# A change to a kernel

A Trainium2 kernel in raw Bass. Each change is traced through the code before it is run; then its result is given, and at the end why.

## The inputs

The reference program's inputs, by name, type and shape:

~~~text
L0_attn_hidden_states: float32 [1, 2048, 128]
L0_attn_w_attn: float32 [128, 384]
L0_attn_b_attn: float32 [384]
L0_attn_w_proj: float32 [128, 128]
L0_attn_b_proj: float32 [128]
L0_ffn_w_gate: float32 [352, 128]
L0_ffn_w_up: float32 [352, 128]
L0_ffn_w_down: float32 [128, 352]
~~~

## The kernel

This version passes the check below. Parts that the changes do not touch are left out, as marked.

~~~python
from contextlib import ExitStack
import concourse.bass as bass
from concourse import mybir
F32 = mybir.dt.float32
BF16 = mybir.dt.bfloat16
I32 = mybir.dt.int32
ALU = mybir.AluOpType
ACT = mybir.ActivationFunctionType
AX_X = mybir.AxisListType.X
P = 128
S, D = 2048, 128
NT = S // P
NH = 16
HD = D // NH
SCALE = float(HD) ** -0.5
GQ = 512
NG = S // GQ
TPG = GQ // P
NQ = NH // 4
PARTS = 3
ROWS = PARTS * PARTS * HD
ROWS_PAD = 96
MROW = ROWS_PAD
K_MAX, K_ST = ROWS_PAD, P
F = 352
BLK = 16
FCH = [(0, 128), (128, 128), (256, 96)]
XW = S + 6 * P + F
NB = XW // BLK
WHALF = (XW - S) // 2
W_PIECES = [2, 3]
X_PIECES = [0, 1, 4, 5]
PIECES = {n: (S + WHALF * k, WHALF) for k, n in enumerate(W_PIECES)}
PIECES.update({n: (S - GQ * (k + 1), GQ) for k, n in enumerate(X_PIECES)})
VC = HD + 1
SLOTS = 8
BANKS = 7
OUT_BANK = 7
WARM = 30
NEG = -1e30
EPS = 1e-5
BELOW_TIE = 1.0 - 3 * 2.0 ** -23
EXPONENT = 0x7F800000
ROUND = 1.5 * 2.0 ** 22
CHUNKS = [3, 2, 1, 0]
GROUPS = [3, 2, 0, 1]
TILES = [TPG * g + a for g in GROUPS for a in range(TPG)]
FIRST_LEAD = 74
SOON, SOON_MORE = 32, 24
FFN_AT, FFN_GAP = 150, 118
CHUNK_AT = [0, 0, 2, 60]
FP4_RANK = 6.5
STATS_RANK = 1
STATS_AFTER = [("DVE", ("rest", 1, 1))]
SCALE_RANK = 1
CHUNK_NORM = 1
BY_POOL = 1
SILU_STAGES, FP4_STAGES = 8, 6
MAX_AHEAD, EXP_AHEAD, VEC_AHEAD = 3, 2, 3
POOL_QUEUE, LAST_QUEUE = 3800, 1500
MROWS = 3
FILL = 200
SEEN = 60
PV_SWITCH = 310
ROWS_COPY, ROWS_ISSUE = 560, 620
PE_COL, PE_DRAIN = 1 / 2.4, 165
ACT_COL, ACT_START, ACT_DRAIN = 0.834, 50, 120
VEC_COL, VEC_START, VEC_DRAIN = 1.042, 64, 88
POOL_COL, POOL_START = 2.04, 220
DMA_ROWS, DMA_LATE_ROWS, DMA_HEADS, DMA_CHUNK = 6000, 4500, 8000, 17000
ROWS_BY_ACT, OUT_SLACK = 5, 3000
def plan():
    units = [(g, hq) for g in GROUPS for hq in range(NQ)]
    steps = [(u, b) for u, (g, _) in enumerate(units) for b in reversed(range(TPG * g, NT))]
    blocks = [min(b - TPG * units[u][0] + 1, TPG) for u, b in steps]
    first_step = {u: min(s for s, (v, _) in enumerate(steps) if v == u) for u in range(len(units))}
    last_step = {u: max(s for s, (v, _) in enumerate(steps) if v == u) for u in range(len(units))}
    unit_work = [4 * sum(blocks[first_step[u]:last_step[u] + 1]) for u in range(len(units))]
    total = sum(unit_work)
    queues = {e: {} for e in ("PE", "ACT", "DVE", "POOL")}
    def add(engine, item, took, drain, needs, at=0, rank=2):
        queues[engine].setdefault(item[0], []).append((item, took, drain, needs, at, rank))
    def pe(item, columns, needs, **more):
        add("PE", item, columns * PE_COL + 15, PE_DRAIN, needs, **more)
    def act(item, columns, needs, n=1, **more):
        add("ACT", item, n * (ACT_START + ACT_COL * columns), ACT_DRAIN, needs, **more)
    def vec(item, columns, needs, **more):
        add("DVE", item, VEC_START + VEC_COL * columns, VEC_DRAIN, needs, **more)
    def pool(item, took, needs, **more):
        add("POOL", item, took, 0, needs, **more)
    add("DVE", ("inv",), 700, 100, [], rank=0)
    add("DVE", ("kfill", 0), 3300, 100, [], rank=0)
    add("ACT", ("qzero", 0), 2700, 200, [], rank=0)
    pool(("consts",), 11000, [], rank=0)
    for ci in range(NG):
        at = CHUNK_AT[ci]
        first = [("ACT", ("sel", 1, 3))]
        add("DVE", ("stats", ci), 1450, 100, [("DMA", ("x", ci))] + (STATS_AFTER if ci else []), rank=STATS_RANK)
        if ci in (0, NG - 1):
            add("ACT", ("sqrt", ci), 200, 100, [("DVE", ("stats", ci))], rank=0)
        rooted = ("ACT", ("sqrt", 0 if ci == 0 else NG - 1))
        if ci < BY_POOL:
            add("DVE", ("scale", ci), 2800, 100, [rooted], at=at, rank=1 if ci < 2 else 3)
        else:
            add("DVE", ("scale", ci), 700, 100, [rooted], at=at if CHUNK_NORM else 0, rank=SCALE_RANK)
            pool(("scale", ci), 2600, [("DVE", ("scale", ci))], rank=1)
        pe(("xnT", ci), 8 * P, [("DVE" if ci < BY_POOL else "POOL", ("scale", ci))], rank=1)
        act(("xnT", ci), GQ, [("PE", ("xnT", ci))], rank=1)
        for t in range(2):
            pe(("qk", ci, t), 4 * GQ, [("ACT", ("xnT", ci))], rank=1)
            act(("qf", ci, t), GQ * 1.2, [("PE", ("qk", ci, t))] + ([("DMA", ("parts", ci - 1, t))] + first if ci else []),
                n=2 if ci else 1, rank=1)
            if ci == 0:
                vec(("rest", t, 0), GQ, [("ACT", ("qf", ci, t))], rank=0)
                vec(("rest", t, 1), GQ, [("ACT", ("p2", ci, t))], rank=0)
            else:
                pool(("split", 2 * ci + t, 0), 1300, [("ACT", ("qf", ci, t))], rank=0)
                pool(("split", 2 * ci + t, 1), 1300, [("ACT", ("p2", ci, t))], rank=0)
            act(("p2", ci, t), GQ, [("DVE", ("rest", t, 0)) if ci == 0 else ("POOL", ("split", 2 * ci + t, 0))], rank=1)
        pe(("v", ci), 4 * GQ, [("ACT", ("xnT", ci))] + first, rank=3)
        act(("v", ci), P, [("PE", ("v", ci))], n=4, rank=3)
        if ci:
            add("ACT", ("kfill", ci), 3500, 200, first, at=at, rank=4)
            if ci == 1:
                add("ACT", ("qzero", 1), 3500, 200, first, at=at, rank=4)
    for k in range(FILL):
        pe(("warm", k), 2 * P, [("POOL", ("consts",))], rank=9)
    for h in range(4):
        for t in range(2):
            pe(("sel", t, h), PARTS * GQ, [("DVE", ("rest", t, 1)), ("POOL", ("consts",))], rank=1)
        vec(("sel", 0, h), GQ, [("PE", ("sel", 0, h))], rank=0)
        act(("sel", 1, h), GQ * 1.2, [("PE", ("sel", 1, h))], rank=0)
    for k in range(NG):
        pe(("dist", k), 4 * GQ, [("DMA", ("hankel",)), ("POOL", ("consts",))] + first, rank=4)
        act(("dist", k), GQ, [("PE", ("dist", k))], rank=3)
    for n in range(len(PIECES)):
        at_first = [("PE", ("xnT", X_PIECES.index(n))) if n in X_PIECES else ("DMA", ("weights",))]
        for k in range(3):
            vec(("fp4", n, k), (GQ, 64, 150)[k], [("DVE", ("fp4", n, k - 1))] if k else at_first, rank=FP4_RANK)
        pool(("unit", n), 1345, [("DVE", ("fp4", n, 2))], rank=2)
        act(("below", n), GQ, [("POOL", ("unit", n))], rank=3)
        vec(("fp4", n, 4), GQ, [("ACT", ("below", n))] + ([("POOL", ("fp4", n - 1, 1))] if n else []), rank=FP4_RANK)
        act(("floor4", n), GQ, [("DVE", ("fp4", n, 4))], n=2, rank=3)
        for k in range(3):
            pool(("fp4", n, k), (1345, 1345, 1015)[k], [("POOL", ("fp4", n, k - 1)) if k else ("ACT", ("floor4", n))], rank=1)
    for m in range(3):
        pe(("wT", m), 6 * P, [("POOL", ("fp4", W_PIECES[1], 2))], rank=3)
        act(("wT", m), F, [("PE", ("wT", m))], rank=2)
    for k in range(NG):
        pe(("xqT", k), 8 * P, [("POOL", ("fp4", X_PIECES[k], 2)), ("PE", ("v", k)), ("PE", ("qk", k, 1))], rank=3)
        act(("xqT", k), GQ, [("PE", ("xqT", k))], rank=2)
    for u, (g, hq) in enumerate(units):
        for a in range(TPG):
            for j in range(4):
                for c in range(g, NG):
                    n = GQ - P * a if c == g else GQ
                    item = ("max", u, a, j, c)
                    h = 4 * hq + j
                    if g == GROUPS[0]:
                        needs = [("DVE", ("sel", 0, h)), ("ACT", ("sel", 1, h))] if hq == 0 else [
                            ("DMA", ("heads", 0 if hq == 1 else 1))]
                    else:
                        needs = [("DMA", ("q", u // NQ)), ("DMA", ("k", CHUNKS.index(c)))]
                    if u >= 2:
                        needs.append(("DVE", ("parts", u - 2, 1)))
                    pe(item, n + (P if c == g else 0), needs, rank=6)
                    vec(item, n, [("PE", item)], rank=6)
        for k in range(2):
            needs = [("DVE", item)] + ([("POOL", ("minor", u - 2))] if k == 0 and u >= 2 else
                                       [("PE", ("rows", u - 2))] if k and u >= 2 else [])
            vec(("parts", u, k), 64, needs, rank=0)
        pool(("minor", u), 740, [("DVE", ("parts", u, 1))], rank=0)
        pe(("rows", u), 6 * P, [("POOL", ("minor", u))], rank=0)
        add("ACT", ("rows", u), ROWS_COPY + (PARTS * ROWS_ISSUE if u < ROWS_BY_ACT else 0), 0,
            [("PE", ("rows", u))] + ([("DMA", ("rows", u - MROWS))] if u >= MROWS else []), rank=0)
    for e in range(4 * len(steps)):
        s = e // 4
        u, b = steps[s]
        n = P * blocks[s]
        needs = [("DMA", ("rows", u))]
        if units[u][0] == GROUPS[0]:
            needs += [("ACT", ("dist", NG - 1))] if e == 0 else []
        pe(("st", e), n + (P if b < TPG * units[u][0] + TPG else 0), needs, rank=6)
        act(("st", e), n, [("PE", ("st", e))], rank=5)
    for s, (u, b) in enumerate(steps):
        needs = [("any", ("weigh", 4 * s + j)) for j in range(4)] + [("ACT", ("v", CHUNKS.index(b // TPG)))]
        if s == first_step[u] and u:
            needs.append(("ACT", ("evac", u - 1)))
        if s == 0 and FILL:
            needs.append(("PE", ("warm", FILL - 1)))
        pe(("pv", s), 4 * P * blocks[s] + PV_SWITCH, needs, rank=5)
        if s == last_step[u]:
            g, hq = units[u]
            act(("evac", u), GQ, [("PE", ("pv", s))] + ([("DVE", ("norm", u - 2))] if u >= 2 else []), rank=0)
            pe(("close", u), 8 * P, [("ACT", ("evac", u))], rank=2)
            vec(("norm", u), GQ, [("PE", ("close", u))] + ([("PE", ("turn", u // NQ - 1))] if hq == 0 and u else [])
                + ([("PE", ("wT", 2))] if u == 0 else []), rank=0)
            if hq == NQ - 1:
                gi = u // NQ
                pe(("turn", gi), 8 * P, [("DVE", ("norm", u))], rank=2)
                act(("turn", gi), GQ, [("PE", ("turn", gi))] + ([("PE", ("project", gi - 1))] if gi else []), rank=2)
                pe(("project", gi), 4 * GQ, [("ACT", ("turn", gi))], rank=2)
                vec(("add", gi), GQ, [("PE", ("project", gi))], rank=1)
    for i in range(NT):
        at = FFN_AT + FFN_GAP * i
        needs = [("ACT", ("wT", 2)), ("ACT", ("xqT", NG - 1))] + ([("ACT", ("hT", i - 1))] if i else [])
# ... lines 207 to 225 left out
    def lead_at(work):
        for (x0, y0), (x1, y1) in zip(corners, corners[1:]):
            if work <= x1:
                return y0 + (y1 - y0) * (work - x0) / (x1 - x0)
        return total
# ... lines 231 to 243 left out
    def released(o):
# ... lines 245 to 251 left out
        if kind == "qk":
            by = ("DVE", ("rest", o[2], 0)) if o[1] == 0 else ("ACT", ("qf",) + o[1:])
        if kind == "st":
            if o[1] // 2 not in pair_vec:
# ... lines 256 to 258 left out
    def free_banks(now):
        return [b for b in range(BANKS) if holder[b] is None or (released(holder[b]) or 1e12) <= now]
    def ready(engine, head, now):
        item, _, _, needs, at, _ = head
        if work["st"] < at:
            return None
        last = 0.0
        for e, o in needs:
            when = seen.get((weighed_by.get(o[1]) if e == "any" else e, o))
            if when is None:
                return None
            last = max(last, when)
        return last
# ... lines 272 to 296 left out
    def take(engine, head, now):
# ... lines 298 to 300 left out
        if engine == "PE" and kind not in ("pv", "hT", "down", "warm"):
            for o in [("gate", item[1]), ("up", item[1])] if kind == "gu" else [item]:
                b = min(free_banks(now), key=lambda k: (released(holder[k]) if holder[k] else 0, k))
                bank_of[o], prior[o], holder[b] = b, holder[b], o
        if engine == "PE" and kind in ("max", "st"):
# ... lines 306 to 335 left out
        if kind == "rows" and engine == "ACT":
            seen[("DMA", item)] = end + (DMA_ROWS if item[1] < ROWS_BY_ACT else DMA_LATE_ROWS)
            if item[1] >= ROWS_BY_ACT:
                late.append((end, item))
        if item == ("rest", 1, 1):
            for part in range(2):
                seen[("DMA", ("heads", part))] = end + DMA_HEADS * (1 + part)
# ... lines 343 to 365 left out
    while True:
        busy = [e for e in queues if any(left[e].get(k, 0) < len(q) for k, q in queues[e].items())]
        if not busy:
            break
        engine = min(busy, key=lambda e: clock[e])
        now = clock[engine]
        best, soonest = None, None
# ... lines 373 to 399 left out
def build(nc, x, w_attn, b_attn, w_proj, b_proj, w_gate, w_up, w_down, out):
# ... lines 401 to 405 left out
    def before(o, kind):
        return sum(1 for p in orders["DVE"][:orders["DVE"].index(o)] if p[0] == kind)
    def weighed(n, vec):
        return sum(1 for v in pair_vec[:n] if v == vec)
    def heads_weighed(n):
        return sum(1 for e in range(n) if pair_vec[e // 2])
    def parts_of(u):
        g, hq = units[u]
        return g, hq, len(range(g, NG))
    with ExitStack() as ctx:
        def sb(name, shape, dt):
            return ctx.enter_context(nc.sbuf_tensor(name, shape, dt))
        def sem(name):
            return ctx.enter_context(nc.semaphore(name))
        psum = ctx.enter_context(nc.psum_tensor("psum", [P, 8, 512], F32))
# ... lines 421 to 461 left out
        sel = ring_flat[:, 4096:4096 + 2 * PARTS * 256].bitcast(BF16).rearrange(
            "p (t i j r) -> p t i j r", t=2, i=PARTS, j=4)
        qpart = sb("qpart", [P, 2, PARTS, GQ], BF16)
        mxp = sb("mxp", [P, 2, TPG * 4, NG], F32)
        mneg = sb("mneg", [P, 2, TPG, 4], F32)
        mres = sb("mres", [P, 2, TPG, 4], F32)
        mpart = sb("mpart", [P, 2, TPG, PARTS, 4], BF16)
        mrow = sb("mrow", [4 * PARTS, MROWS, GQ], BF16)
        inv_dram = nc.dram_tensor("inv_dram", [P * (S // P + 1)], F32, kind="Internal").ap()
        parts_dram = nc.dram_tensor("parts_dram", [2, NG, PARTS, HD, NH, GQ], BF16, kind="Internal").ap()
        x_loaded = [sem(f"x_loaded{c}") for c in range(NG)]
        wa_loaded = sem("wa_loaded")
        w_loaded = sem("w_loaded")
        zeroed = sem("zeroed")
        hankel_loaded = sem("hankel_loaded")
        dist_psum = sem("dist_psum")
        dist_ready = sem("dist_ready")
        pool_seq = sem("pool_seq")
        consts_ready = sem("consts_ready")
        iota_ready = sem("iota_ready")
        inv_ready = sem("inv_ready")
        inv_stored = sem("inv_stored")
        vec_seq = sem("vec_seq")
        var_ready = sem("var_ready")
        std_ready = sem("std_ready")
        xn_ready = sem("xn_ready")
        rstd_ready = sem("rstd_ready")
        centred = sem("centred")
        xn_pool = sem("xn_pool")
        xnT_psum = sem("xnT_psum")
        xnT_ready = sem("xnT_ready")
        qk_psum = sem("qk_psum")
        v_psum = sem("v_psum")
        v_ready = sem("v_ready")
        sel_ready = sem("sel_ready")
        sel_psum = sem("sel_psum")
        sel_k_ready = sem("sel_k_ready")
        sel_q_ready = sem("sel_q_ready")
        krow_seq = sem("krow_seq")
        rounds_ready = sem("rounds_ready")
        krow_ready = sem("krow_ready")
        k_filled_vec = sem("k_filled_vec")
        k_filled_act = sem("k_filled_act")
        q_zeroed = sem("q_zeroed")
        part1_ready = sem("part1_ready")
        copy_ready = sem("copy_ready")
        rest1_vec = sem("rest1_vec")
        rest1_pool = sem("rest1_pool")
        part2_ready = sem("part2_ready")
        part3_vec = sem("part3_vec")
        part3_pool = sem("part3_pool")
        fp4_most = sem("fp4_most")
        fp4_scale_ready = sem("fp4_scale_ready")
        fp4_inverse = sem("fp4_inverse")
        unit_ready = sem("unit_ready")
        below_ready = sem("below_ready")
        fp4_exponent = sem("fp4_exponent")
        floor4_seq = sem("floor4_seq")
        late_loaded = sem("late_loaded")
        heads_loaded = [sem(f"heads_loaded{i}") for i in range(2)]
        bn_seq = sem("bn_seq")
        parts_stored = [sem(f"parts_stored{n}") for n in range(2 * NG)]
        vones_ready = sem("vones_ready")
        kop_loaded = [sem(f"kop_loaded{c}") for c in range(NG)]
        qop_loaded = [sem(f"qop_loaded{c}") for c in range(NG)]
        round_ready = sem("round_ready")
        xwq_ready = sem("xwq_ready")
        fp4_seq = sem("fp4_seq")
        xqT_psum = sem("xqT_psum")
        xqT_ready = sem("xqT_ready")
        wT_psum = sem("wT_psum")
        wT_ready = sem("wT_ready")
        gu_psum = sem("gu_psum")
        up_copied = sem("up_copied")
        curve_seq = sem("curve_seq")
        curve_ready = sem("curve_ready")
        fround_ready = sem("fround_ready")
        floor_seq = sem("floor_seq")
        silu_seq = sem("silu_seq")
        mneg_ready = sem("mneg_ready")
        parts_seq = sem("parts_seq")
        hq_seq = sem("hq_seq")
        hq_ready = sem("hq_ready")
        hT_psum = sem("hT_psum")
        hones_ready = sem("hones_ready")
        hT_ready = sem("hT_ready")
        down_psum = sem("down_psum")
        down_used = sem("down_used")
        scores_psum = sem("scores_psum")
        max_used = sem("max_used")
        mparts_ready = sem("mparts_ready")
        mT_psum = sem("mT_psum")
        mT_ready = sem("mT_ready")
        mrow_loaded = [sem(f"mrow_loaded{i}") for i in range(MROWS)]
        st_psum = sem("st_psum")
        exp_done = sem("exp_done")
        weighed_vec = sem("weighed_vec")
        weighed_pool = sem("weighed_pool")
        pv_done = sem("pv_done")
        o_ready = sem("o_ready")
        oT_psum = sem("oT_psum")
        att_ready = sem("att_ready")
        attT_psum = sem("attT_psum")
        attT_ready = sem("attT_ready")
        proj_psum = sem("proj_psum")
        fin_ready = sem("fin_ready")
        stored = sem("stored")
        block = ctx.enter_context(nc.Block())
        def head(e):
            u, b = steps[e // 4]
            d = b - TPG * units[u][0]
            return u, b, d, P * min(d + 1, TPG)
        def bank(*o):
            return psum[:, bank_of[o], :]
        def gate_of(i):
            return bank("gate", i)[:, 0:F]
        def famax_of(i):
            return bank("gate", i)[:, F:F + F // BLK]
        def down_of(i):
            return bank("gate", i)[:, 0:D]
        x_t = x[0].rearrange("(t p) d -> p t d", p=P)
        out_t = out[0].rearrange("(t p) d -> p t d", p=P)
        N_W = 6
        first_keys = slice(GQ * CHUNKS[0], GQ * (CHUNKS[0] + 1))
        def rest(t):
            return qc[t][:]
        def load_k(sp, c, h0, h1, signal):
            for i in range(PARTS):
                r = PARTS * HD * i
                sp.dma_start(kop[r:r + PARTS * HD, h0:h1, GQ * c:GQ * (c + 1)],
                             parts_dram[1, c, :, :, h0:h1].rearrange("j d h n -> (j d) h n")).then_inc(signal, 16)
        def load_q(sp, gi, h0, h1, signal):
            for i in range(PARTS):
                r = PARTS * HD * i
                part_i = parts_dram[0, GROUPS[gi], i:i + 1, :, h0:h1].rearrange("i d h n -> i d (h n)")
                sp.dma_start(qop[r:r + PARTS * HD, gi % 2, h0:h1, :].rearrange("p h n -> p (h n)"),
                             part_i.to_broadcast([PARTS, HD, (h1 - h0) * GQ])).then_inc(signal, 16)
        def load_rows(queue, u):
            hq = parts_of(u)[1]
            for i in range(PARTS):
                queue.dma_start(qop[MROW + i:MROW + i + 1, u // NQ % 2, 4 * hq:4 * hq + 4, :],
                                mrow[4 * i:4 * i + 4, u % MROWS, :]).then_inc(mrow_loaded[u % MROWS], 16)
        def slot(p):
            return ring[:, p % SLOTS]
        def weights(d, n):
            return dist[:, S - P - P * d:S - P - P * d + n]
        @block.sync
        def _(sp):
            for c in CHUNKS:
                sp.dma_start(xin[:, TPG * c:TPG * (c + 1), :], x_t[:, TPG * c:TPG * (c + 1), :]
                             ).then_inc(x_loaded[c], 16)
            sp.wait_ge(inv_ready, 1)
            sp.dma_start(inv_dram.rearrange("(p n) -> p n", p=P), invd[:]).then_inc(inv_stored, 16)
            sp.wait_ge(inv_stored, 16)
            sp.dma_start(hankel, bass.AP(inv_dram.tensor, 0, [[1, P], [1, S]])).then_inc(hankel_loaded, 16)
            for ci, c in enumerate(CHUNKS):
                h0 = 4 if ci == 0 else 0
                for i in range(PARTS):
                    for t in range(2):
                        n = 2 * ci + t
                        if i < 2:
                            sp.wait_ge((part1_ready, part2_ready)[i], n + 1)
                        elif ci == 0:
                            sp.wait_ge(part3_vec, t + 1)
                        else:
                            sp.wait_ge(part3_pool, n - 1)
                        sp.dma_start(parts_dram[t, c, i, :, h0:].rearrange("d h n -> h d n"),
                                     qpart[HD * h0:, t, i]).then_inc(parts_stored[n], 16)
                sp.wait_ge(parts_stored[2 * ci], 16 * PARTS)
                sp.wait_ge(parts_stored[2 * ci + 1], 16 * PARTS)
                if ci == 0:
                    sp.wait_ge(k_filled_vec, 1)
                    sp.wait_ge(q_zeroed, 1)
                    for part, (h0, h1) in enumerate(((4, 8), (8, NH))):
                        load_q(sp, 0, h0, h1, heads_loaded[part])
                        load_k(sp, c, h0, h1, heads_loaded[part])
                    sp.wait_ge(zeroed, 1)
                    for m, w in enumerate((w_gate, w_up)):
                        o = S + 3 * P * m
                        sp.dma_start(xw[:, o:o + 2 * P].rearrange("p (t k) -> p t k", t=2),
                                     w[0:2 * P, :].rearrange("(t p) k -> p t k", p=P)).then_inc(w_loaded, 16)
                        sp.dma_start(xw[0:F - 2 * P, o + 2 * P:o + 3 * P], w[2 * P:F, :]).then_inc(w_loaded, 16)
                    sp.dma_start(xw[:, S + 6 * P:XW], w_down).then_inc(w_loaded, 16)
                    sp.dma_start(wp[:], w_proj).then_inc(w_loaded, 16)
                    sp.dma_start(bv[:], b_attn[2 * D:3 * D].rearrange("(p o) -> p o", o=1)).then_inc(late_loaded, 16)
                    sp.dma_start(wdT[F - 2 * P:F - 2 * P + 1, 2], b_proj.rearrange("(a n) -> a n", a=1)).then_inc(late_loaded, 16)
                else:
                    sp.wait_ge(k_filled_act, ci)
                    load_k(sp, c, 0, NH, kop_loaded[c])
                    if c == GROUPS[1]:
                        sp.wait_ge(q_zeroed, 2)
                        load_q(sp, 1, 0, NH, qop_loaded[c])
            for o in orders["SP"]:
                if o[0] == "q":
                    gi = o[1]
                    last = (NQ * (gi - 2) + NQ - 1, TPG * GROUPS[gi - 2])
                    sp.wait_ge(st_psum, 4 * step_no[last] + 4)
                    load_q(sp, gi, 0, NH, qop_loaded[GROUPS[gi]])
                if o[0] == "rows":
                    sp.wait_ge(mT_ready, o[1] + 1)
                    load_rows(sp, o[1])
                if o[0] == "out":
                    gi, g = o[1], GROUPS[o[1]]
                    sp.wait_ge(fin_ready, gi + 1)
                    sp.wait_ge(down_used, TPG * (gi + 1))
                    sp.dma_start(out_t[:, TPG * g:TPG * (g + 1), :],
                                 xin[:, TPG * g:TPG * (g + 1), :]).then_inc(stored, 16)
            sp.wait_ge(stored, 16 * NG)
        @block.gpsimd
        def _(pool):
            g_ = nc.gpsimd
            g_.iota(invd[:].bitcast(I32), pattern=[[-1, S // P + 1]], base=S,
                    channel_multiplier=-(S // P + 1)).then_inc(iota_ready, 1)
            g_.memset(krow[:], 1.0).then_inc(krow_seq, 1)
            g_.memset(krow2[:], 1.0019378662109375).then_inc(krow_seq, 1)
            g_.memset(rounds[:, 0:1], -ROUND).then_inc(rounds_ready, 1)
            g_.memset(rounds[:, 1:2], ROUND).then_inc(rounds_ready, 1)
            g_.memset(sel.rearrange("p t i j r -> p (t i j r)").bitcast(F32), 0.0).then_inc(pool_seq, 1)
            for n, k in enumerate((krow2, krow)):
                pool.wait_ge(krow_seq, 2 + n)
                g_.affine_select(out=k[:], in_=k[:], compare_op=ALU.is_ge, fill=0.0, base=-MROW,
                                 pattern=[[0, 1]], channel_multiplier=1).then_inc(krow_seq, 1)
                pool.wait_ge(krow_seq, 3 + n)
                g_.affine_select(out=k[:], in_=k[:], compare_op=ALU.is_ge, fill=0.0, base=MROW + PARTS - 1,
                                 pattern=[[0, 1]], channel_multiplier=-1).then_inc(krow_ready, 1)
            g_.memset(identf[:], 0.0).then_inc(pool_seq, 1)
            g_.memset(identb[:], 0.0).then_inc(pool_seq, 1)
            pool.wait_ge(pool_seq, 3)
            for m in (identf, identb):
                g_.affine_select(out=m[:], in_=m[:], compare_op=ALU.not_equal, fill=1.0, base=0,
                                 pattern=[[-1, P]], channel_multiplier=1).then_inc(consts_ready, 1)
            pool.wait_ge(consts_ready, 2)
            for i in range(PARTS):
                for j in range(4):
                    d8 = identb[:, HD * j:HD * (j + 1)].rearrange("p (o d) -> p o d", o=1).to_broadcast([P, PARTS, HD])
                    of_q = sel[:, 0, i, j, 24 * i:24 * i + 24].rearrange("p (k d) -> p k d", d=HD)
                    of_k = sel[:, 1, i, j, 0:72].rearrange("p (k e) -> p k e", e=24)[:, :, HD * i:HD * (i + 1)]
                    g_.tensor_copy(of_q, d8).then_inc(sel_ready, 1)
                    g_.tensor_copy(of_k, d8).then_inc(sel_ready, 1)
            g_.memset(xw[:, S:S + 6 * P], 0.0).then_inc(zeroed, 1)
            g_.memset(tri_q[:], 0.0).then_inc(pool_seq, 1)
            g_.memset(tri_k[:], 0.0).then_inc(pool_seq, 1)
            g_.memset(flip[:], 0.0).then_inc(pool_seq, 1)
            g_.memset(mxp[:].rearrange("p a b c -> p (a b c)"), NEG).then_inc(pool_seq, 1)
            pool.wait_ge(pool_seq, 7)
            g_.affine_select(out=flip[:], in_=flip[:], compare_op=ALU.not_equal, fill=1.0, base=1 - P,
                             pattern=[[1, P]], channel_multiplier=1).then_inc(consts_ready, 1)
            g_.affine_select(out=tri_q[:], in_=tri_q[:], compare_op=ALU.is_ge, fill=NEG, base=0,
                             pattern=[[1, P]], channel_multiplier=-1).then_inc(consts_ready, 1)
            g_.affine_select(out=tri_k[:], in_=tri_k[:], compare_op=ALU.is_ge, fill=NEG, base=0,
                             pattern=[[-1, P]], channel_multiplier=1).then_inc(consts_ready, 1)
            heads = vaug[:, :, 0:VC * NH].rearrange("p t (h e) -> p t h e", e=VC)
            g_.memset(heads[:, :, :, HD:VC], 1.0).then_inc(vones_ready, 1)
            g_.memset(vaug[:, :, VC * NH:], 1.0).then_inc(vones_ready, 1)
            for o in orders["POOL"]:
                if o[0] == "scale":
                    tiles = slice(TPG * CHUNKS[o[1]], TPG * (CHUNKS[o[1]] + 1))
                    n = o[1] - BY_POOL
                    xn = xw[:, 0:S].rearrange("p (t d) -> p t d", d=D)[:, tiles]
                    pool.wait_ge(rstd_ready, n + 1)
                    g_.tensor_tensor(xn, xin[:, tiles], moments[:, tiles, 0:1].to_broadcast([P, TPG, D]),
                                     ALU.subtract).then_inc(centred, 1)
                    pool.wait_ge(centred, n + 1)
                    g_.tensor_tensor(xn, xn, st1[:, 0, tiles].rearrange("p (t o) -> p t o", o=1).to_broadcast(
                        [P, TPG, D]), ALU.mult).then_inc(xn_pool, 1)
                if o[0] == "split":
                    _, n, k = o
                    t = n % 2
                    if k == 0:
                        pool.wait_ge(part1_ready, n + 1)
                        pool.wait_ge(copy_ready, n - 1)
                        g_.tensor_tensor(rest(t), rest(t), qpart[:, t, 0], ALU.subtract).then_inc(rest1_pool, 1)
                    else:
                        pool.wait_ge(part2_ready, n + 1)
                        g_.tensor_tensor(qpart[:, t, 2], rest(t), qpart[:, t, 1], ALU.subtract).then_inc(part3_pool, 1)
                if o[0] == "unit":
                    n = o[1]
                    x0, w = PIECES[n]
                    blocks = xw[:, x0:x0 + w].rearrange("p (a b) -> p a b", b=BLK)
                    pool.wait_ge(fp4_inverse, n + 1)
                    g_.tensor_tensor(blocks, blocks, amax[:, x0 // BLK:(x0 + w) // BLK].rearrange(
                        "p (a o) -> p a o", o=1).to_broadcast([P, w // BLK, BLK]), ALU.mult).then_inc(unit_ready, 1)
                if o[0] == "fp4":
                    _, n, k = o
                    x0, w = PIECES[n]
                    v, c = xw[:, x0:x0 + w], qx[:, 0:w]
                    if k == 0:
                        pool.wait_ge(round_ready, n + 1)
                        g_.tensor_tensor(v, v, c, ALU.add).then_inc(fp4_seq, 1)
                    if k == 1:
                        pool.wait_ge(fp4_seq, 2 * n + 1)
                        g_.tensor_tensor(v, v, c, ALU.subtract).then_inc(fp4_seq, 1)
                    if k == 2:
                        pool.wait_ge(fp4_seq, 2 * n + 2)
                        blocks = v.rearrange("p (a b) -> p a b", b=BLK)
                        g_.tensor_tensor(blocks, blocks, sc[:, x0 // BLK:(x0 + w) // BLK].rearrange(
                            "p (a o) -> p a o", o=1).to_broadcast([P, w // BLK, BLK]), ALU.mult).then_inc(xwq_ready, 1)
                        if n == len(PIECES) - 1:
                            pool.wait_ge(xwq_ready, n + 1)
                            g_.memset(hT[F - 2 * P:F - 2 * P + 1, :, 2], 1.0).then_inc(hones_ready, 1)
                            pool.wait_ge(hones_ready, 1)
                if o[0] == "weigh":
                    p = o[1] // 2
                    _, _, d, n = head(o[1])
                    if weighed(p, False) == 0:
                        pool.wait_ge(dist_ready, NG)
                    pool.wait_ge(exp_done, 2 * p + 2)
                    both = weights(d, n).rearrange("p (o n) -> p o n", o=1).to_broadcast([P, 2, n])
                    g_.tensor_tensor(slot(p)[:, :, 0:n], slot(p)[:, :, 0:n], both, ALU.mult).then_inc(weighed_pool, 1)
                if o[0] == "minor":
                    u = o[1]
                    s = u % 2
                    pool.wait_ge(mneg_ready, 2 * u + 2)
                    g_.tensor_tensor(mres[:, s], mneg[:, s], mpart[:, s, :, 0], ALU.subtract).then_inc(parts_seq, 1)
                    pool.wait_ge(parts_seq, 2 * u + 1)
                    g_.tensor_copy(mpart[:, s, :, 1], mres[:, s]).then_inc(parts_seq, 1)
                    pool.wait_ge(parts_seq, 2 * u + 2)
                    g_.tensor_tensor(mpart[:, s, :, 2], mres[:, s], mpart[:, s, :, 1],
# ... lines 780 to 792 left out
        def _(act):
# ... lines 794 to 797 left out
            def constant(out, heads, which):
                a, b = krow2[:], out.bitcast(F32)
                source = a.rearrange("p (a b) -> p a b", b=1).to_broadcast([P, heads, GQ // 2])
                return a_.activation(b, source, ACT.Identity, scale=0.0, bias=a if which == "k" else 0.0)
            for o in orders["ACT"]:
                if o[0] == "qzero":
                    act.wait_ge(krow_ready, 1)
                    h0 = 4 if o[1] == 0 else 0
                    constant(qop[:, o[1], h0:], NH - h0, "q").then_inc(q_zeroed, 1)
                if o[0] == "kfill":
                    c = CHUNKS[o[1]]
# ... lines 809 to 818 left out
                if o[0] == "qf":
# ... lines 820 to 824 left out
                    if ci >= 1:
                        act.wait_ge(parts_stored[n - 2], 16 * PARTS)
                    if ci == 1:
                        act.wait_ge(sel_psum, len(sel_no))
                        act.wait_ge(part3_vec, t + 1)
                    a_.activation(qpart[:, t, 0], bank("qk", ci, t), ACT.Identity,
                                  bias=bqk[:, t:t + 1]).then_inc(part1_ready, 1)
                    if ci >= 2:
                        act.wait_ge(part3_pool, n - 3)
                    if ci >= 1:
                        a_.activation(rest(t), bank("qk", ci, t), ACT.Identity,
                                      bias=bqk[:, t:t + 1]).then_inc(copy_ready, 1)
                if o[0] == "p2":
# ... lines 838 to 840 left out
                    else:
                        act.wait_ge(rest1_pool, 2 * ci + t - 1)
                    a_.activation(qpart[:, t, 1], rest(t), ACT.Identity).then_inc(part2_ready, 1)
                if o[0] == "sel":
                    h = o[2]
# ... lines 846 to 849 left out
                if o[0] == "v":
# ... lines 851 to 853 left out
                    for a in range(TPG):
                        ins = a_.activation(
                            vaug[:, TPG * c + a, 0:VC * NH].rearrange("p (h e) -> p h e", e=VC)[:, :, 0:HD],
                            bank(*o)[:, P * a:P * (a + 1)].rearrange("p (h d) -> p h d", d=HD), ACT.Identity)
                    ins.then_inc(v_ready, 1)
                if o[0] == "dist":
# ... lines 860 to 876 left out
                if o[0] == "below":
                    n = o[1]
                    v = xw[:, PIECES[n][0]:PIECES[n][0] + PIECES[n][1]]
                    act.wait_ge(unit_ready, n + 1)
                    a_.activation(v, v, ACT.Identity, scale=BELOW_TIE).then_inc(below_ready, 1)
                if o[0] == "floor4":
                    n = o[1]
# ... lines 884 to 886 left out
                    act.wait_ge(fp4_exponent, n + 1)
                    a_.activation(c, c, ACT.Relu, scale=ROUND, bias=rounds[:, 0:1]).then_inc(floor4_seq, 1)
                    act.wait_ge(floor4_seq, n + 1)
                    a_.activation(c, c, ACT.Identity, bias=rounds[:, 1:2]).then_inc(round_ready, 1)
# ... lines 891 to 898 left out
                if o[0] == "curve":
                    i = o[1]
                    a_.activation(fbuf[:, 2], gate_of(i), ACT.Abs).then_inc(curve_seq, 1)
                    a_.activation(fbuf[:, 3], gate_of(i), ACT.Relu, scale=-1.0).then_inc(curve_seq, 1)
                    act.wait_ge(curve_seq, 2 * i + 1)
                    a_.activation(fbuf[:, 2], fbuf[:, 2], ACT.Tanh, scale=0.5).then_inc(curve_ready, 1)
                    act.wait_ge(curve_seq, 2 * i + 2)
                    a_.activation(fbuf[:, 3], fbuf[:, 3], ACT.Exp, scale=-1.0).then_inc(curve_ready, 1)
                if o[0] == "floor":
                    i = o[1]
                    if i == 0:
                        act.wait_ge(rounds_ready, 2)
                    act.wait_ge(silu_seq, SILU_STAGES * (i + 1))
                    a_.activation(fbuf[:, 1], gate_of(i), ACT.Relu, scale=ROUND, bias=rounds[:, 0:1]).then_inc(floor_seq, 1)
                    act.wait_ge(floor_seq, i + 1)
                    a_.activation(fbuf[:, 1], fbuf[:, 1], ACT.Identity, bias=rounds[:, 1:2]).then_inc(fround_ready, 1)
# ... lines 915 to 924 left out
                if o[0] == "st":
# ... lines 926 to 936 left out
                    a_.activation(scores if pair_vec[p] else slot(p)[:, e % 2, 0:n], scores,
                                  ACT.Exp, scale=SCALE).then_inc(exp_done, 1)
                if o[0] == "rows":
                    u = o[1]
# ... lines 941 to 963 left out
        def _(vec):
            v_ = nc.vector
            count = [0]
            def seq(ins):
                count[0] += 1
                ins.then_inc(vec_seq, 1)
                vec.wait_ge(vec_seq, count[0])
            def spread(ap, n, k):
                return ap.rearrange("p (a o) -> p a o", o=1).to_broadcast([P, n, k])
            xn = xw[:, 0:S].rearrange("p (t d) -> p t d", d=D)
            def tiles_of(ci):
                return range(TPG * CHUNKS[ci], TPG * CHUNKS[ci] + TPG)
            def row_stats(ci):
                tiles = tiles_of(ci)
                vec.wait_ge(x_loaded[CHUNKS[ci]], 16)
                for t in tiles:
                    v_.bn_stats(stats[:, t % TPG], xin[:, t]).then_inc(bn_seq, 1)
                for a, t in enumerate(tiles):
                    vec.wait_ge(bn_seq, 8 * ci + a + 1)
                    v_.bn_aggr(moments[:, t], stats[:, t % TPG]).then_inc(bn_seq, 1)
                vec.wait_ge(bn_seq, 8 * ci + 8)
                v_.tensor_scalar(st1[:, 2, tiles[0]:tiles[0] + TPG], moments[:, tiles[0]:tiles[0] + TPG, 1],
                                 0.25, 0.25 * EPS, ALU.mult, ALU.add).then_inc(var_ready, 1)
# ... lines 987 to 1001 left out
            def inverse_list():
                vec.wait_ge(iota_ready, 1)
                seq(v_.tensor_copy(invd[:], invd[:].bitcast(I32)))
                seq(v_.tensor_scalar(invd[:], invd[:], 1.0, None, ALU.max))
                v_.reciprocal(invd[:], invd[:]).then_inc(inv_ready, 1)
# ... lines 1007 to 1030 left out
            for o in orders["DVE"]:
# ... lines 1032 to 1037 left out
                if o[0] == "stats":
                    row_stats(o[1])
                if o[0] == "scale":
                    row_scale(o[1])
                if o[0] == "rest":
                    _, t, k = o
                    if k == 0:
                        vec.wait_ge(part1_ready, t + 1)
                        v_.scalar_tensor_tensor(out=rest(t), in0=bank("qk", 0, t), scalar=bqk[:, t:t + 1],
                                                in1=qpart[:, t, 0], op0=ALU.add,
                                                op1=ALU.subtract).then_inc(rest1_vec, 1)
                    else:
                        vec.wait_ge(part2_ready, t + 1)
                        v_.tensor_tensor(qpart[:, t, 2], rest(t), qpart[:, t, 1], ALU.subtract).then_inc(part3_vec, 1)
                if o[0] == "sel":
                    vec.wait_ge(sel_psum, sel_no[o] + 1)
# ... lines 1054 to 1129 left out
                if o[0] == "norm":
# ... lines 1131 to 1138 left out
                    else:
                        vec.wait_ge(att_ready, u)
                    seq(v_.reciprocal(rz[:], o4[:, :, :, HD]))
                    v_.tensor_tensor(att[:, :, 32 * hq:32 * hq + 32].rearrange("p t (j d) -> p t j d", d=HD),
                                     o4[:, :, :, 0:HD],
                                     rz[:].rearrange("p t (j o) -> p t j o", o=1).to_broadcast([P, TPG, 4, HD]),
                                     ALU.mult).then_inc(att_ready, 1)
                if o[0] == "add":
# ... lines 1147 to 1155 left out
        def _(pe):
# ... lines 1157 to 1160 left out
            def bank_free(*o):
# ... lines 1162 to 1164 left out
                if kind == "max":
                    pe.wait_ge(max_used, max_no[prior[o]] + 1)
                elif kind == "st" and pair_vec[which // 2]:
                    pe.wait_ge(weighed_vec, heads_weighed(which + 1))
                elif kind == "st":
                    pe.wait_ge(exp_done, which + 1)
                elif kind == "sel":
                    pe.wait_ge((sel_q_ready, sel_k_ready)[which], prior[o][2] + 1)
                elif kind == "xnT":
                    pe.wait_ge(xnT_ready, which + 1)
                elif kind == "qk" and which == 0:
                    pe.wait_ge(rest1_vec, prior[o][2] + 1)
                elif kind == "qk":
                    pe.wait_ge(copy_ready, 2 * which + prior[o][2] - 1)
                elif kind == "v":
                    pe.wait_ge(v_ready, which + 1)
                elif kind == "dist":
                    pe.wait_ge(dist_ready, which + 1)
                elif kind == "rows":
                    pe.wait_ge(mT_ready, which + 1)
                elif kind == "close":
                    pe.wait_ge(att_ready, which + 1)
                elif kind == "turn":
                    pe.wait_ge(attT_ready, which + 1)
                elif kind == "wT":
                    pe.wait_ge(wT_ready, which + 1)
                elif kind == "xqT":
                    pe.wait_ge(xqT_ready, which + 1)
                elif kind == "up":
                    pe.wait_ge(up_copied, which + 1)
                elif kind == "gate":
                    pe.wait_ge(down_used, which + 1)
                elif kind == "project":
                    pe.wait_ge(fin_ready, which + 1)
                else:
# ... lines 1200 to 1202 left out
            for o in orders["PE"]:
# ... lines 1204 to 1233 left out
                if o[0] == "sel":
                    _, t, h = o
                    bank_free(*o)
                    pe.wait_ge(sel_ready, 24)
                    pe.wait_ge(part3_vec, t + 1)
                    for i in range(PARTS):
                        ins = mm(bank(*o), sel[:, t, i, h], qpart[:, t, i], start=(i == 0), stop=(i == PARTS - 1))
                    ins.then_inc(sel_psum, 1)
                if o[0] == "dist":
# ... lines 1243 to 1384 left out
_INS = ['L0_attn_hidden_states', 'L0_attn_w_attn', 'L0_attn_b_attn', 'L0_attn_w_proj', 'L0_attn_b_proj',
        'L0_ffn_w_gate', 'L0_ffn_w_up', 'L0_ffn_w_down']
_OUTS = [((1, S, D), 'float32')]
def kernel(**inputs):
# ... lines 1389 to 1394 left out
    for name in _INS:
        a = _np.ascontiguousarray(inputs[name])
        arrays[f"in_{name}_dram"] = a
        args.append(nc.dram_tensor(f"in_{name}_dram", a.shape, _mybir.dt.from_np(a.dtype), kind="ExternalInput").ap())
    for i, (shape, dtype) in enumerate(_OUTS):
        dt = _mybir.dt.from_np(_np.dtype(dtype))
        args.append(nc.dram_tensor(f"out_{i}_dram", shape, dt, kind="ExternalOutput").ap())
# ... lines 1402 to 1406 left out
~~~

## The check

Each version is built for the chip and then run in the instruction-level simulator with its race detector on. The run must end, and the outputs must be finite and agree with the reference within bounds. A version can fail by a data race, a semaphore race, a deadlock, NaN or inf, wrong values, a read of memory that it has not written, or a refusal by the build. The simulator fills memory that was never written with NaN and refuses most reads of bytes that still belong to an earlier tile.

## Change 1, to the kernel above

~~~diff
--- before.py
+++ after.py
@@ -51,9 +51,9 @@
 CHUNK_AT = [0, 0, 2, 60]
 FP4_RANK = 6.5
 STATS_RANK = 1
-STATS_AFTER = [("DVE", ("rest", 1, 1))]
+STATS_AFTER = [("DVE", ("scale", 0))]
 SCALE_RANK = 1
-CHUNK_NORM = 1
+CHUNK_NORM = 0
 BY_POOL = 1
 SILU_STAGES, FP4_STAGES = 8, 6
 MAX_AHEAD, EXP_AHEAD, VEC_AHEAD = 3, 2, 3
@@ -616,17 +616,17 @@
             sp.dma_start(hankel, bass.AP(inv_dram.tensor, 0, [[1, P], [1, S]])).then_inc(hankel_loaded, 16)
             for ci, c in enumerate(CHUNKS):
                 h0 = 4 if ci == 0 else 0
-                for i in range(PARTS):
-                    for t in range(2):
-                        n = 2 * ci + t
-                        if i < 2:
-                            sp.wait_ge((part1_ready, part2_ready)[i], n + 1)
-                        elif ci == 0:
-                            sp.wait_ge(part3_vec, t + 1)
-                        else:
-                            sp.wait_ge(part3_pool, n - 1)
-                        sp.dma_start(parts_dram[t, c, i, :, h0:].rearrange("d h n -> h d n"),
-                                     qpart[HD * h0:, t, i]).then_inc(parts_stored[n], 16)
+                in_order = [(i, t) for i in range(PARTS) for t in range(2)]
+                for i, t in in_order if ci == 0 else sorted(in_order, key=lambda o: o[1]):
+                    n = 2 * ci + t
+                    if i < 2:
+                        sp.wait_ge((part1_ready, part2_ready)[i], n + 1)
+                    elif ci == 0:
+                        sp.wait_ge(part3_vec, t + 1)
+                    else:
+                        sp.wait_ge(part3_pool, n - 1)
+                    sp.dma_start(parts_dram[t, c, i, :, h0:].rearrange("d h n -> h d n"),
+                                 qpart[HD * h0:, t, i]).then_inc(parts_stored[n], 16)
                 sp.wait_ge(parts_stored[2 * ci], 16 * PARTS)
                 sp.wait_ge(parts_stored[2 * ci + 1], 16 * PARTS)
                 if ci == 0:
~~~

### Trace

1. The diff, hunk by hunk.
 - `STATS_AFTER`: the DVE items `("stats", 1..3)` depend in `plan()` on DVE `("scale", 0)` instead of `("rest", 1, 1)`. Touched at run time: `stats`, `moments`, `st1[:, 2]`, `bn_seq`, `var_ready`.
 - `CHUNK_NORM = 0`: DVE `("scale", ci)` for ci 1, 2, 3 gets `at=0` instead of 0, 2, 60. Everything behind it may move: POOL `scale`, PE `xnT`/`qk`, ACT `xnT`/`qf`/`p2`, POOL `split`.
 - Sync loop: for ci >= 1 the six stores of `qpart` go t-major instead of part-major. Touched: `part1_ready`, `part2_ready`, `part3_pool`, `parts_stored[n]`, `parts_dram`. Chunk 0 keeps its order.

2. Stats moved earlier: are the reused `stats[:, t % TPG]` slots safe?
 Chunk ci=0 uses `bn_seq` 1..8, ci=1 uses 9..16, ci=3 uses 25..32. Before each `bn_aggr`, `vec.wait_ge(bn_seq, 8 * ci + a + 1)` covers its `bn_stats`. Each `row_stats` ends with `vec.wait_ge(bn_seq, 8 * ci + 8)`, so the next chunk's `bn_stats` begins after all reads of the slots have completed. Input comes through `x_loaded[CHUNKS[ci]]` at 16, the full count of the only DMA on that semaphore. The four x loads stand first on the sync queue, behind no wait, so DVE cannot stall on them for ever.

3. Can early stats disturb chunk 0's `st1` or `moments`?
 The slices are `tiles[0]:tiles[0] + TPG`: tiles 12..15 for ci=0, then 8..11, 4..7, 0..3. They are disjoint. The stats follow DVE `scale 0` in the plan, which itself follows ACT `sqrt 0`. The body of `row_scale` is partly left out, and nothing is claimed about its scratch.

4. Early POOL `scale`: does it write bytes with another owner?
 It writes `xw[:, 0:S]` for one chunk's tiles, after `pool.wait_ge(rstd_ready, n + 1)`, with `centred` n+1 between its two instructions (n = 0, 1, 2). That wait orders the second instruction's read of `xn` after the first one's write. The `zeroed` memset and the weight loads lie at columns S and up. The in-place fp4 work on x pieces depends on PE `xnT` of the same chunk in the plan. The fp4 head wait is left out, but its relation to its own chunk is not altered.

5. T-major stores: do the thresholds still name the right producers?
 ci=1: order (0,0),(1,0),(2,0),(0,1),(1,1),(2,1). n=2 waits `part1_ready` 3, `part2_ready` 3, `part3_pool` 1; n=3 waits 4, 4, 2.
 ci=2: n=4 waits 5, 5, `part3_pool` 3; n=5 waits 6, 6, 4.
 ci=3: n=6 waits 7, 7, 5; n=7 waits 8, 8, 6.
 `part3_pool` counts splits from n=2, so split n leaves n-1. Plan queues are lists per item kind, each appended ci by ci and t by t. Each counter in this branch has one incrementing engine.
 `sorted` is stable, so parts remain 0, 1, 2 within each t. Each `parts_stored[n]` receives exactly three DMAs and is only awaited at `16 * PARTS` = 48. By the DMA page's rule only the full count says all data landed, and 48 is that full count.

6. Overwrite of `qpart` by the next chunk.
 ACT `qf` waits `parts_stored[n - 2]` at 48 before writing `qpart[:, t, 0]`. That covers all three parts' stores. Part 1 is written later by `p2` after the split, and part 2 by POOL after `part2_ready`. For ci=1, `sel_psum` at `len(sel_no)` and `part3_vec` at t+1 additionally cover the selector matmuls and the chunk-0 subtraction. `rest(t)` is protected by `part3_pool` at n-3: for n=4 that is 1, split 2's end; for n=7 it is 4, split 5's end. At ci=1 the same `part3_vec` wait covers it. No race here.

7. Does the new sync order create a circular wait with ACT?
 `qf(2,0)` needs `parts_stored[2]`. Formerly the third store of t=0 was issued behind waits for `part1_ready` 4 and `part2_ready` 4, that is, behind `p2(1,1)`. If a plan placed `qf(2,0)` ahead of `p2(1,1)` on ACT, that order would lock. T-major removes it: the stores on `parts_stored[2]` now stand behind no wait for a t=1 item of chunk 1. `parts_stored[3]` needs `p2(1,1)`, whose plan predecessors do not include `qf(2,1)`. The hunk loosens this wait.

8. A second circular wait: sync between chunks.
 Before chunk 2's stores, sync executes `sp.wait_ge(k_filled_act, ci)` with 1 and, as `CHUNKS[1]` equals `GROUPS[1]` = 2, `sp.wait_ge(q_zeroed, 2)`. `qf(3,0)` waits `parts_stored[4]`, a chunk-2 store. So ACT must have issued `kfill 1` and `qzero 1` before `qf(3,0)`. The plan's listed needs of `qf(3,0)` do not name them, and they have rank 4 against `qf`'s 1. Formerly `at=60` held chunk 3 far behind. Can ACT now take `qf(3,0)` first?
 `kfill 1` and `qzero 1` are ready once ACT `sel(1,3)` ends, with `at=0`; `qf(1,0)` has the same gate. After that come `qf(1,*)`, POOL splits of 1300 ns, `p2`, a store's modelled time, `qf(2,*)`, more splits and a second store's time before `qf(3,0)`. During two round trips ACT has idle stretches, filled by rank 3 items such as `v` and `dist`, then the two 3500 ns rank 4 items. The likely order is therefore safe. The exact seen-times of `("DMA", ("parts", ...))` and the selection lines are left out, so this remains a possibility rather than a shown lock.

9. Sync for chunk 3 waits `k_filled_act` 2, with kfill 2 held by `at=2`. Does something before st 2 need chunk-3 stores? No `qf` exists for ci=4. Group 3's scores use `heads` and its `st` uses rows and `dist`; `load_k` of later chunks serves later groups. No cycle.

10. Banks: `qk` outputs of chunks 1..3 can now sit waiting for `first`.
 At worst six banks are held, of `BANKS = 7`. `sel` needs one bank at a time, freed by DVE or ACT through `sel_q_ready`/`sel_k_ready`. `xnT` banks are freed by ACT without `first`, and `v` and `dist` start only after `first`. One bank remains to make progress. Reuse waits follow `prior[o]`; for `qk` at ci=1, t=0, `copy_ready` 2*1+0-1 = 1 is the right count, and at ci=3, t=1 it is 6. Parts of `bank_free` and `take` are left out.

11. Weighing. No new operand, shape or buffer appears, and the math is the same. The riskiest new access is the earlier overwrite of `qpart` by `qf`, closed by `act.wait_ge(parts_stored[n - 2], 16 * PARTS)`. The remaining doubt is a deadlock by ACT order in step 8; the idle time in the store round trips makes it unlikely. The forecast is that the version passes, with deadlock the most likely failure.

Verdict before the run: it passes the check (chance of passing: 75 in 100).

### Result

The version passed the check.

## Why change 1 passed

A near version deadlocked:

~~~text
DeadlockException: Deadlock detected!
simulate(): machine quiescent with 59 timeline(s) still parked — deadlock:
  core 0 I-1139: parked on SemWait { wait: SyncWait { sync_type: semaphore, id: 159, ant_name: Some("parts_stored4"), wait_mode: sem_ge_imm, wait_value: Some(48), wait_reg: None }, receive_overhead_ns: 8 }
  core 0 I-126: parked on SemWait { wait: SyncWait { sync_type: semaphore, id: 141, ant_name: Some("part2_ready"), wait_mode: sem_ge_imm, wait_value: Some(6), wait_reg: None }, receive_overhead_ns: 0 }
[cut]
~~~

From that version to this one:

~~~diff
--- before.py
+++ after.py
@@ -617,15 +617,15 @@
             for ci, c in enumerate(CHUNKS):
                 h0 = 4 if ci == 0 else 0
-                for i in range(PARTS):
-                    for t in range(2):
-                        n = 2 * ci + t
-                        if i < 2:
-                            sp.wait_ge((part1_ready, part2_ready)[i], n + 1)
-                        elif ci == 0:
-                            sp.wait_ge(part3_vec, t + 1)
-                        else:
-                            sp.wait_ge(part3_pool, n - 1)
-                        sp.dma_start(parts_dram[t, c, i, :, h0:].rearrange("d h n -> h d n"),
-                                     qpart[HD * h0:, t, i]).then_inc(parts_stored[n], 16)
+                in_order = [(i, t) for i in range(PARTS) for t in range(2)]
+                for i, t in in_order if ci == 0 else sorted(in_order, key=lambda o: o[1]):
+                    n = 2 * ci + t
+                    if i < 2:
+                        sp.wait_ge((part1_ready, part2_ready)[i], n + 1)
+                    elif ci == 0:
+                        sp.wait_ge(part3_vec, t + 1)
+                    else:
+                        sp.wait_ge(part3_pool, n - 1)
+                    sp.dma_start(parts_dram[t, c, i, :, h0:].rearrange("d h n -> h d n"),
+                                 qpart[HD * h0:, t, i]).then_inc(parts_stored[n], 16)
                 sp.wait_ge(parts_stored[2 * ci], 16 * PARTS)
                 sp.wait_ge(parts_stored[2 * ci + 1], 16 * PARTS)
~~~

The place most likely to break was the loop between sync's stores and ACT's next chunk. `qf` executes `act.wait_ge(parts_stored[n - 2], 16 * PARTS)`, so for chunk 3, t=0 (n=6) it needs all three stores on `parts_stored[4]`.

The near version issued stores part-major. For ci=2 its third store on `parts_stored[4]`, part 2, stood behind the part-1, t=1 store, which waits `part2_ready` at 6, the p2(2,1) on ACT. Its message shows one wait on `parts_stored4` at 48 and one on `part2_ready` at 6. The message names no engines, but sync reaches its own wait on `parts_stored[4]` only after issuing all three stores, so by the printed waits the first is ACT at qf(3,0). The second fits sync, or POOL's split of n=5, and both need p2(2,1). With qf(3,0) before p2(2,1) in ACT's order, neither sync nor ACT can advance.

The line that keeps the new version right is `sorted(in_order, key=lambda o: o[1])`. Within the loop of ci=2, the three stores of n=4 now wait only on `part1_ready` 5, `part2_ready` 5 and `part3_pool` 3, none of which needs that chunk's t=1 work. The deciding rule comes from the code: each queue executes its waits in the order written.

The original kernel has the part-major loop too. `CHUNK_NORM = 1`, which passed `at` 60 to chunk 3's DVE scale, and the later `STATS_AFTER` likely kept the fatal ACT order away; neither was run separately.

On a chip. No chip run of this version is shown, and a pass in the simulator leaves that open.

The trace in hindsight. Step 7 decided it: the old order made `parts_stored` for t=0 depend on t=1's p2, and t-major removes that. It illustrated the lock with qf(2,0) and p2(1,1); the near run points to the same lock one chunk later, qf(3,0) and p2(2,1).

Steps 5 and 6 recount correctly: 48 per `parts_stored`, `part3_pool` 1 to 6, and 1 and 4 in `qf`. The pass settles, for the order built, step 8's doubt over `q_zeroed` 2 and `k_filled_act` 1, which had rested on a guess about idle ACT time. Steps 3, 4, 8 and 10 leaned on left-out parts of `row_scale`, the fp4 head wait, plan selection, `bank_free` and `take`.

To carry over. When a schedule lets the next chunk start earlier, walk each in-order queue's waits and check that the stores a consumer awaits do not sit behind a wait on work that the consumer's own engine issues later.
